# A change to a kernel

A Trainium2 kernel in raw Bass. Each change is traced through the code before it is run; then its result is given, and at the end why.

## The inputs

The reference program's inputs, by name, type and shape:

~~~text
L0_attn_x: float32 [4, 4096, 512]
L0_attn_Wq: float32 [512, 512]
L0_attn_bq: float32 [512]
L0_attn_Wk: float32 [512, 512]
L0_attn_bk: float32 [512]
L0_attn_Wv: float32 [512, 512]
L0_attn_bv: float32 [512]
L0_attn_Wo: float32 [512, 512]
L0_attn_bo: float32 [512]
L0_ffn_weight: float32 [512, 512]
L0_ffn_bias: float32 [512]
~~~

## The kernel

This version passes the check below. Parts that the changes do not touch are left out, as marked.

~~~python
from contextlib import ExitStack
import concourse.bass as bass
from concourse import mybir
F32 = mybir.dt.float32
F32R = mybir.dt.float32r
FP8 = mybir.dt.float8e4
ALU = mybir.AluOpType
ACT = mybir.ActivationFunctionType
AX_X = mybir.AxisListType.X
P = 128
NSEQ, LEN, D = 4, 4096, 512
HEADS, DH = 16, 32
G = D // P
HPG = P // DH
TILES = LEN // P
ROWS = NSEQ * P
BLOCK = 32
NBLK = D // BLOCK
FP6_MAX = 7.5
MX_EPS = 1e-30
DEN_EPS = 1e-6
LN_EPS = 1e-5
FP8_SHIFT = 64.0
SEG = 4 + P
CARRY = 3
W0, W1, W2 = range(3)
BANK_ORDER = [
# ... lines 28 to 34 left out
BANK_OF = dict(BANK_ORDER)
STAGES = [stage for stage, _ in BANK_ORDER]
def tile_of(stage):
    name, n = stage
    if name in ("xd", "f") or stage == ("o", 3):
        return -1
    return 1 if name == "x" else 0
def count(tile, n, per=4):
    return tile * per + n + 1
def build(nc, x, wq, wk, wv, wo, wf, bq, bk, bv, bo, bf, consts, out):
    ctx = ExitStack()
    with ctx:
        def sb(name, shape, dt=F32):
            return ctx.enter_context(nc.sbuf_tensor(name, shape, dt))
        def ps(name, shape):
            return ctx.enter_context(nc.psum_tensor(name, shape, F32))
        def sem(name):
            return ctx.enter_context(nc.semaphore(name))
# ... lines 53 to 68 left out
        x_in = sb("x_in", [P, NSEQ, D])
# ... lines 70 to 73 left out
        KT = sb("KT", [P, G, NSEQ, SEG])
        QT = sb("QT", [P, G, ROWS])
        V = sb("V", [P, NSEQ, D])
        kc = sb("kc", [P, G, NSEQ, SEG])
# ... lines 78 to 82 left out
        A = sb("A", [P, HPG, G, P])
        S = sb("S", [P, NSEQ, G, DH])
# ... lines 85 to 87 left out
        x_res = sb("x_res", [P, NSEQ, D])
        o_buf = sb("o_buf", [P, 2, D])
        q8 = sb("q8", [P, NSEQ, D], FP8)
        amax = sb("amax", [P, NSEQ, NBLK])
# ... lines 92 to 100 left out
        F_PLACE = [0, 1, 0, 2]
        f_out = [f_buf[:, 0, :], f_buf[:, 1, :], f_buf[:, 0, :], xd[:]]
        norms = ("x", "o", "r", "f")
        bn = {n: sb(f"bn_{n}", [P, NSEQ, 6]) for n in norms}
# ... lines 105 to 164 left out
        seen = {n: sem(f"seen_{n}") for n in norms}
# ... lines 166 to 169 left out
        scanned = sem("scanned")
        kc_set = sem("kc_set")
# ... lines 172 to 188 left out
        rstd_set = {n: sem(f"rstd_set_{n}") for n in norms}
# ... lines 190 to 193 left out
        STAGE = {"k": V[:], "q": QT[:], "v": past_att[:].rearrange("p b j t -> p b (j t)"),
                 "o": kc[:].rearrange("p g b t -> p (g b t)")[:, 0:G * D].rearrange("p (g d) -> p g d", g=G)}
        W_DRAM = {"k": wk, "q": wq, "v": wv, "o": wo}
        W_ORDER = "kqov"
        N_SMALL = 7
# ... lines 199 to 201 left out
        def wait_apart(engine, semaphore, value):
            engine.wait_ge(semaphore, value)
            engine.sem_inc(passed, 1)
        def bank(stage):
            return work[BANK_OF[stage]]
        def by_group(flat):
            return flat.rearrange("p (g t) -> p g t", g=G)
        def had_before(stage, here, before):
            at = STAGES.index(stage)
            for back in range(1, at + len(STAGES) + 1):
                turns, other = (at - back) // len(STAGES), STAGES[(at - back) % len(STAGES)]
                if BANK_OF[other] == BANK_OF[stage] and tile_of(other) in (before if turns else here):
                    return other, turns
            return None
        def take(engine, i, stage, here, before):
            found = had_before(stage, here, before)
            if found is None:
                return
            other, turns = found
            reader, per = freed[other[0]]
            engine.wait_ge(reader, count(i + turns + tile_of(other), other[1], per))
        def tokens(t, g):
            return t[:, g, :, SEG - P:SEG]
        def by_seq(flat):
            return flat.rearrange("p (b t) -> p b t", b=NSEQ)
        def kcq(ops, g):
            return ops.tensor_tensor(tokens(kc, g), tokens(kc, g), by_seq(QT[:, g, :]), ALU.mult)
        block = ctx.enter_context(nc.Block())
        @block.sync
        def _(sp):
            for s in f_place_free:
                sp.sem_inc(s, 16)
            def load_x(tile, b):
                if not (isinstance(tile, int) and tile == 0):
                    sp.wait_ge(xn_set, count(tile - 1, b))
                sp.dma_start(x_in[:, b, :], x[b, bass.ts(tile, P), :]).then_inc(x_in_loaded[b], 16)
            def load_res(tile, b):
                if isinstance(tile, int) and tile == 0:
                    sp.wait_ge(sel_set, 1)
                else:
                    sp.wait_ge(out_set, count(tile - 1, b))
                sp.dma_start(x_res[:, b, :], x[b, bass.ts(tile, P), :]).then_inc(x_res_loaded[b], 16)
            def store(tile, b):
                sp.wait_ge(out_set, count(tile, b))
                sp.dma_start(out[b, bass.ts(tile, P), :], f_out[b]).then_inc(f_place_free[F_PLACE[b]], 16)
            def turn(i, prev, cur, nxt):
                for b in range(NSEQ):
                    if nxt:
                        load_x(i + 1, b)
                for b in range(NSEQ):
                    if prev:
                        store(i - 1, b)
                    if cur:
                        load_res(i, b)
            def load(dst, src, signal):
                sp.dma_start(dst, src).then_inc(signal, 16)
            load_x(0, 0)
            load_x(0, 1)
# ... lines 260 to 283 left out
        def _(pe):
            def product3(dst, st_hi, st_lo, mv_hi, mv_lo):
                for c in range(G):
                    nc.tensor.matmul(dst, st_hi(c), mv_hi(c), start=(c == 0), stop=False)
                    nc.tensor.matmul(dst, st_hi(c), mv_lo(c), start=False, stop=False)
                    last = nc.tensor.matmul(dst, st_lo(c), mv_hi(c), start=False, stop=(c == G - 1))
                return last
            def by_feature(m, g):
                cols = slice(g * P, (g + 1) * P)
                return product3(score_bank[g][:].rearrange("p g t -> p (g t)"),
                                lambda c: w_hi[m][:, c, cols], lambda c: w_lo[m][:, c, cols],
                                lambda c: xT_hi[:, c, :], lambda c: xT_lo[:, c, :])
            def by_row(m, b, hi, lo, cols):
                return product3(bank((m, b))[:], lambda c: hi[:, c, cols], lambda c: lo[:, c, cols],
                                lambda c: w_hi[m][:, c, :], lambda c: w_lo[m][:, c, :])
            def transposes(stage, src):
                for g in range(G):
                    last = nc.tensor.transpose(bank(stage)[:, g * P:(g + 1) * P], src(g), ident[:])
                return last
            def wf_transposes(g):
                if g < 2:
                    pe.wait_ge(wf_quantised, 4)
                else:
                    pe.wait_ge(wf_lo_set, g - 1)
                for c in range(G):
                    last = nc.tensor.transpose(wf_bank[g % 2][:, c * P:(c + 1) * P], A[:, c, g, :], ident[:])
                last.then_inc(wf_tr, 1)
            def weights(i, m):
                if isinstance(i, int) and i == 0:
                    pe.wait_ge(w_lo_set, 1 + W_ORDER.index(m))
            def turn(i, here, before):
                prev, cur, nxt = -1 in here, 0 in here, 1 in here
                first = isinstance(i, int) and i == 0
                def k(g):
                    if cur:
                        if g == 0:
                            pe.wait_ge(xT_set, count(i, 3))
                            weights(i, "k")
                        by_feature("k", g).then_inc(k_mm, 1)
                def q(g):
                    if cur:
                        pe.wait_ge(k_set, count(i, g))
                        weights(i, "q")
                        by_feature("q", g).then_inc(q_mm, 1)
                def v(b):
                    if cur:
                        take(pe, i, ("v", b), here, before)
                        if first and b == 0:
                            pe.wait_ge(wf_lo_set, G)
                        weights(i, "v")
                        by_row("v", b, xT_hi, xT_lo, slice(b * P, (b + 1) * P)).then_inc(v_mm, 1)
                def denominators():
                    if cur:
                        take(pe, i, ("den", 0), here, before)
                        if first:
                            pe.wait_ge(small_loaded, 16 * N_SMALL)
                        pe.wait_ge(kcq_set[0], count(i, 1, 2))
                        pe.wait_ge(kcq_set[1], count(i, 1, 2))
                        for g in range(G):
                            for b in range(NSEQ):
                                last = nc.tensor.matmul(bank(("den", 0))[b * DH:(b + 1) * DH, 0:P], den_sel[:, g, :],
                                                        kc[:, g, b, SEG - P:SEG], start=(g == 0), stop=(g == G - 1))
                        last.then_inc(den_mm, 1)
                def spread():
                    if cur:
                        if first:
                            pe.wait_ge(sel_set, 1)
                        pe.wait_ge(rden_set, count(i, 0, 1))
                        for g in range(G):
                            for b in range(NSEQ):
                                rows = slice(b * DH, (b + 1) * DH)
                                last = nc.tensor.matmul(score_bank[b][:, g, :], bc_sel[rows, g, :], rden[rows, :],
                                                        start=True, stop=True)
                                if g == G - 1:
                                    last.then_inc(bc_mm, 1)
# ... lines 359 to 370 left out
                def kn(b):
                    if cur:
                        take(pe, i, ("kn", b), here, before)
                        transposes(("kn", b), lambda g: KT[:, g, b, SEG - P:SEG]).then_inc(kn_tr, 1)
                def past_products():
                    if cur:
# ... lines 377 to 413 left out
                def x_transposes(b):
                    if nxt:
                        take(pe, i, ("x", b), here, before)
                        pe.wait_ge(xn_set, count(i + 1, b))
                        transposes(("x", b), lambda g: xn[:, g * P:(g + 1) * P]).then_inc(x_tr, 1)
                def o(tile, b):
                    take(pe, i, ("o", b), here, before)
                    pe.wait_ge(oT_set, count(tile, b))
                    weights(i, "o")
                    by_row("o", b, oT_hi, oT_lo, slice(0, P)).then_inc(o_mm, 1)
                def xd_transposes(b):
                    if prev:
                        take(pe, i, ("xd", b), here, before)
                        pe.wait_ge(xd_set, count(i - 1, b))
                        transposes(("xd", b), lambda g: xd[:, g * P:(g + 1) * P]).then_inc(xd_tr, 1)
                def f(b):
                    if prev:
                        take(pe, i, ("f", b), here, before)
                        pe.wait_ge(xdT_set, count(i - 1, b))
                        by_row("f", b, xdT_hi[b % 2], xdT_lo[b % 2], slice(0, P)).then_inc(f_mm, 1)
                k(0)
                if prev:
                    o(i - 1, 3)
                xd_transposes(0)
# ... lines 438 to 445 left out
                xd_transposes(2)
                if first:
                    wf_transposes(0)
                    wf_transposes(1)
                q(2)
                q(3)
                if first:
                    wf_transposes(2)
                    wf_transposes(3)
# ... lines 455 to 506 left out
        def _(act):
            def high(m):
                act.wait_ge(w_loaded[m], 16)
                nc.scalar.copy(w_hi[m][:], STAGE[m]).then_inc(w_hi_set, 1)
            def wf_high(g):
                act.wait_ge(wf_tr, g + 1)
                nc.scalar.copy(w_hi["f"][:, g, :], wf_bank[g % 2][:]).then_inc(wf_hi_set, 1)
            def selectors():
                act.wait_ge(small_loaded, 16 * N_SMALL)
                nc.scalar.copy(bc_sel[:].rearrange("p g c -> p (g c)"), x_res[:, 0, :]).then_inc(sel_set, 1)
            def x_hi(tile, b):
                act.wait_ge(x_tr, count(tile, b))
                nc.scalar.copy(xT_hi[:, :, b * P:(b + 1) * P], by_group(bank(("x", b))[:])).then_inc(xT_hi_set, 1)
            def norm(tile, n, b, dst, src):
                act.wait_ge(rstd_set[n], count(tile, b))
                return nc.scalar.activation(dst, src, ACT.Identity, bias=shift[n][:, b:b + 1],
                                            scale=rs[n][:, b:b + 1])
            def x_norm(tile, b):
                if b > 0:
                    act.wait_ge(x_tr, count(tile, b - 1))
                elif not (isinstance(tile, int) and tile == 0):
                    act.wait_ge(x_tr, count(tile - 1, 3))
                norm(tile, "x", b, xn[:], x_in[:, b, :]).then_inc(xn_set, 1)
            def turn(i, prev, cur, nxt):
                first = isinstance(i, int) and i == 0
                def clamped_exp(m, g, mm, added, clamped, exp_done):
                    minus_bias = {"q": minus_bias_q, "k": minus_bias_k}[m]
                    act.wait_ge(mm, count(i, g))
                    if added is not None:
                        act.wait_ge(*added)
                    y = score_bank[g][:].rearrange("p g t -> p (g t)")
                    nc.scalar.activation(exp_t[:, g % 2, :], y, ACT.Relu, bias=minus_bias[:, g:g + 1],
                                         scale=-1.0).then_inc(clamped, 1)
                    act.wait_ge(clamped, count(i, g))
                    nc.scalar.activation(exp_t[:, g % 2, :], exp_t[:, g % 2, :], ACT.Exp,
                                         scale=-1.0).then_inc(exp_done, 1)
                def k(g):
                    if cur:
                        if g >= 2:
                            added = (k_set, count(i, g - 2))
                        elif first:
                            added = None
                        else:
                            added = (q_set, count(i - 1, g + 2))
                        clamped_exp("k", g, k_mm, added, k_clamped, k_exp)
                def q(g):
                    if cur:
                        added = (q_set, count(i, g - 2)) if g >= 2 else (k_set, count(i, g + 2))
                        clamped_exp("q", g, q_mm, added, q_clamped, q_exp)
                def kn(b):
                    if cur:
                        act.wait_ge(kn_tr, count(i, b))
                        if b > 0:
                            act.wait_ge(st_mm, count(i, b - 1))
                        elif not first:
                            act.wait_ge(st_mm, count(i - 1, NSEQ - 1))
                        nc.scalar.copy(Kn[:], bank(("kn", b))[:]).then_inc(kn_set, 1)
                def o_hi(b):
                    if cur:
                        act.wait_ge(att_mm, count(i, b))
                        nc.scalar.copy(oT_hi[:], by_group(bank(("att", b))[:])).then_inc(oT_hi_set, 1)
                def past(j):
                    if cur:
                        act.wait_ge(past_mm, count(i, 0, 1))
                        nc.scalar.copy(past_att[:, :, j, :], score_bank[j][:]).then_inc(past_set, 1)
                def seed(b):
                    if cur:
                        take(act, i, ("att", b), {0}, set())
                        if b == 0:
                            act.wait_ge(past_set, count(i, HPG - 1))
                        nc.scalar.copy(bank(("att", b))[:],
                                       past_att[:, b, :, :].rearrange("p j t -> p (j t)")).then_inc(seeded, 1)
                def state():
                    if cur:
                        act.wait_ge(st_mm, count(i, NSEQ - 1))
                        nc.scalar.copy(S[:], state_bank[:]).then_inc(s_set, 1)
                def o_norm(tile, b):
                    norm(tile, "o", b, o_buf[:, b % 2, :], o_buf[:, b % 2, :]).then_inc(o_normed, 1)
                def r_norm(tile, b):
                    norm(tile, "r", b, o_buf[:, b % 2, :], x_res[:, b, :]).then_inc(r_normed, 1)
                def xd_hi(b):
                    if prev:
                        act.wait_ge(xd_tr, count(i - 1, b))
                        nc.scalar.copy(xdT_hi[b % 2], by_group(bank(("xd", b))[:])).then_inc(xdT_hi_set, 1)
                def f_norm(b):
                    if prev:
                        norm(i - 1, "f", b, f_out[b], f_out[b]).then_inc(f_normed, 1)
                k(0)
                if first:
                    high("q")
                if prev:
                    r_norm(i - 1, 1)
                    o_norm(i - 1, 2)
                xd_hi(0)
                k(1)
                if first:
                    high("o")
                if prev:
                    o_norm(i - 1, 3)
                k(2)
                if prev:
                    r_norm(i - 1, 2)
                k(3)
                if first:
                    high("v")
                xd_hi(1)
                if prev:
                    r_norm(i - 1, 3)
                f_norm(0)
                q(0)
                q(1)
                xd_hi(2)
                if first:
                    wf_high(0)
                    wf_high(1)
                f_norm(1)
                q(2)
                q(3)
                if first:
                    wf_high(2)
                    wf_high(3)
                    selectors()
                xd_hi(3)
                if nxt:
                    x_norm(i + 1, 0)
                kn(0)
# ... lines 633 to 636 left out
                f_norm(3)
                if nxt:
                    x_hi(i + 1, 0)
                    x_norm(i + 1, 1)
                o_hi(0)
                kn(1)
                seed(1)
                if nxt:
                    x_hi(i + 1, 1)
                    x_norm(i + 1, 2)
# ... lines 647 to 650 left out
                seed(2)
                if nxt:
                    x_hi(i + 1, 2)
                    x_norm(i + 1, 3)
# ... lines 655 to 658 left out
                seed(3)
                if nxt:
                    x_hi(i + 1, 3)
                if cur:
# ... lines 663 to 665 left out
            for b in range(NSEQ):
                x_norm(0, b)
                x_hi(0, b)
                if b == 1:
                    high("k")
            act.wait_ge(minus_set, 1)
            turn(0, False, True, True)
            with act.Fori(1, TILES - 1) as i:
                turn(i, True, True, True)
            turn(TILES - 1, True, True, False)
            turn(TILES, True, False, False)
        @block.vector
        def _(dve):
            def low(m):
                dve.wait_ge(w_hi_set, 1 + W_ORDER.index(m))
                nc.vector.tensor_tensor(w_lo[m][:], STAGE[m], w_hi[m][:].bitcast(F32),
                                        ALU.subtract).then_inc(w_lo_set, 1)
                dve.wait_ge(w_lo_set, 1 + W_ORDER.index(m))
            def wf_low(g):
                dve.wait_ge(wf_hi_set, 1 + g)
                nc.vector.tensor_tensor(w_lo["f"][:, g, :], wf_bank[g % 2][:], w_hi["f"][:, g, :].bitcast(F32),
                                        ALU.subtract).then_inc(wf_lo_set, 1)
            def quantise_wf():
                dve.wait_ge(wf_loaded, 16)
                wf_blocks = A[:].rearrange("p j g t -> p (j g t)").rearrange("p (n k) -> p n k", k=BLOCK)
                w8 = q8[:].rearrange("p b d -> p (b d)").rearrange("p (n k) -> p n k", k=BLOCK)
                wide = [P, G * NBLK, BLOCK]
                nc.vector.tensor_reduce(w_amax[:], wf_blocks, AX_X, ALU.max,
                                        apply_absolute_value=True).then_inc(wf_quantised, 1)
                dve.wait_ge(wf_quantised, 1)
                ws = xs[:].rearrange("p b n -> p (b n)")
                rws = rxs[:].rearrange("p b n -> p (b n)")
                nc.vector.tensor_scalar(ws, w_amax[:], FP8_SHIFT / FP6_MAX, FP8_SHIFT * MX_EPS,
                                        ALU.mult, ALU.max).then_inc(wf_quantised, 1)
                dve.wait_ge(wf_quantised, 2)
                nc.vector.reciprocal(rws, ws).then_inc(wf_quantised, 1)
                dve.wait_ge(wf_quantised, 3)
                nc.vector.tensor_tensor(w8, wf_blocks, rws.unsqueeze(2).to_broadcast(wide), ALU.mult,
                                        saturate=False).then_inc(w8_set, 1)
                dve.wait_ge(w8_set, 1)
                nc.vector.tensor_tensor(wf_blocks, w8, ws.unsqueeze(2).to_broadcast(wide),
                                        ALU.mult).then_inc(wf_quantised, 1)
            def stats(tile, n, b, src):
                nc.vector.bn_stats(bn[n][:, b, :], src).then_inc(seen[n], 1)
                wait_apart(dve, seen[n], count(tile, b))
                nc.vector.bn_aggr(mv[n][:, b, :], bn[n][:, b, :]).then_inc(joined[n], 1)
                dve.wait_ge(joined[n], count(tile, b))
                nc.vector.tensor_scalar(ve[n][:, b:b + 1], mv[n][:, b, 1:2], LN_EPS, None,
                                        ALU.add).then_inc(var_set[n], 1)
            def x_stats(tile, b):
                dve.wait_ge(x_in_loaded[b], 16 * count(tile, 0, 1))
                stats(tile, "x", b, x_in[:, b, :])
            def x_lo(tile, b):
                dve.wait_ge(xT_hi_set, count(tile, b))
                cols = slice(b * P, (b + 1) * P)
                nc.vector.tensor_tensor(xT_lo[:, :, cols], by_group(bank(("x", b))[:]),
                                        xT_hi[:, :, cols].bitcast(F32), ALU.subtract).then_inc(xT_set, 1)
            def turn(i, prev, cur, nxt):
                first = isinstance(i, int) and i == 0
                def phi(dst, g, bias_plus_1, exp_done, done):
                    dve.wait_ge(exp_done, count(i, g))
                    nc.vector.scalar_tensor_tensor(dst, by_seq(score_bank[g][:].rearrange("p g t -> p (g t)")),
                                                   bias_plus_1[:, g:g + 1], by_seq(exp_t[:, g % 2, :]),
                                                   ALU.add, ALU.max).then_inc(done, 1)
                def phi_k(g):
                    if cur:
                        phi(tokens(KT, g), g, bias_k_plus_1, k_exp, k_set)
                def phi_q(g):
                    if cur:
                        phi(by_seq(QT[:, g, :]), g, bias_q_plus_1, q_exp, q_set)
                def scan(g):
                    if cur:
                        dve.wait_ge(k_set, count(i, g))
                        if first and g == 0:
                            dve.wait_ge(carry_zeroed, 1)
                            dve.wait_ge(seq_set, 2)
                        nc.vector.tensor_tensor_scan(kc[:, g, :, :].rearrange("p b t -> p (b t)"),
                                                     in_seq[:].rearrange("p b t -> p (b t)"),
                                                     KT[:, g, :, :].rearrange("p b t -> p (b t)"),
                                                     0.0, ALU.mult, ALU.add).then_inc(scanned, 1)
                        dve.wait_ge(scanned, count(i, g))
                        nc.vector.tensor_copy(KT[:, g, :, CARRY], kc[:, g, :, SEG - 1]).then_inc(kc_set, 1)
                def product(g):
                    if cur:
                        dve.wait_ge(q_set, count(i, g))
                        dve.wait_ge(kc_set, count(i, g))
                        kcq(nc.vector, g).then_inc(kcq_set[1], 1)
                def v_bias(b):
                    if cur:
                        dve.wait_ge(v_mm, count(i, b))
                        nc.vector.tensor_tensor(V[:, b, :], bank(("v", b))[:], bias_v[:], ALU.add).then_inc(v_set, 1)
                def invert():
                    if cur:
                        dve.wait_ge(den_mm, count(i, 0, 1))
                        nc.vector.tensor_scalar(den[:], bank(("den", 0))[:, 0:P], DEN_EPS, None,
                                                ALU.max).then_inc(den_clamped, 1)
                        dve.wait_ge(den_clamped, count(i, 0, 1))
                        nc.vector.reciprocal(rinv[:], den[:]).then_inc(den_inverted, 1)
                        dve.wait_ge(den_inverted, count(i, 0, 1))
                        nc.vector.tensor_copy(rinv_hi[:], rinv[:]).then_inc(rden_hi_set, 1)
                        dve.wait_ge(rden_hi_set, count(i, 0, 1))
                        nc.vector.scalar_tensor_tensor(rden[:], rinv_hi[:].bitcast(F32), minus_low[:, 0:1], rinv[:],
                                                       ALU.mult, ALU.add).then_inc(rden_set, 1)
                def divide(b):
                    if cur:
                        dve.wait_ge(bc_mm, count(i, b))
                        cols = slice(b * P, (b + 1) * P)
                        nc.vector.tensor_tensor(QT[:, :, cols], score_bank[b][:], QT[:, :, cols],
                                                ALU.mult).then_inc(qn_set, 1)
                def mask(b):
                    if cur:
                        for j in range(HPG):
                            dve.wait_ge(score_mm, count(i, b * HPG + j, 16))
                            nc.vector.tensor_tensor(A[:, j, :, :], score_bank[j][:],
                                                    causal[:].unsqueeze(1).to_broadcast([P, G, P]),
                                                    ALU.mult).then_inc(a_set, 1)
                def o_lo(b):
                    if cur:
                        dve.wait_ge(oT_hi_set, count(i, b))
                        nc.vector.tensor_tensor(oT_lo[:], by_group(bank(("att", b))[:]), oT_hi[:].bitcast(F32),
                                                ALU.subtract).then_inc(oT_set, 1)
                def o_bias(tile, b):
                    dve.wait_ge(o_mm, count(tile, b))
                    if b >= 2:
                        dve.wait_ge(q8_set, count(tile, b - 2))
                    nc.vector.tensor_tensor(o_buf[:, b % 2, :], bank(("o", b))[:], bias_o[:],
                                            ALU.add).then_inc(o_biased, 1)
                    dve.wait_ge(o_biased, count(tile, b))
                    stats(tile, "o", b, o_buf[:, b % 2, :])
                def r_stats(tile, b):
                    dve.wait_ge(r_set, count(tile, b))
                    stats(tile, "r", b, x_res[:, b, :])
                def quantise(tile, b):
                    z = o_buf[:, b % 2, :]
                    zb = z.rearrange("p (n k) -> p n k", k=BLOCK)
                    dve.wait_ge(r_normed, count(tile, b))
                    nc.vector.tensor_reduce(amax[:, b, :], zb, AX_X, ALU.max,
                                            apply_absolute_value=True).then_inc(amax_set, 1)
                    dve.wait_ge(amax_set, count(tile, b))
                    nc.vector.tensor_scalar(xs[:, b, :], amax[:, b, :], FP8_SHIFT / FP6_MAX, FP8_SHIFT * MX_EPS,
                                            ALU.mult, ALU.max).then_inc(xs_set, 1)
                    dve.wait_ge(xs_set, count(tile, b))
                    nc.vector.reciprocal(rxs[:, b, :], xs[:, b, :]).then_inc(rxs_set, 1)
                    wait_apart(dve, rxs_set, count(tile, b))
                    nc.vector.tensor_tensor(q8[:, b, :].rearrange("p (n k) -> p n k", k=BLOCK), zb,
                                            rxs[:, b, :].unsqueeze(2).to_broadcast([P, NBLK, BLOCK]),
                                            ALU.mult, saturate=False).then_inc(q8_set, 1)
                def xd_lo(b):
                    if prev:
                        dve.wait_ge(xdT_hi_set, count(i - 1, b))
                        nc.vector.tensor_tensor(xdT_lo[b % 2], by_group(bank(("xd", b))[:]),
                                                xdT_hi[b % 2].bitcast(F32), ALU.subtract).then_inc(xdT_set, 1)
                def f_bias(b):
                    if prev:
                        dve.wait_ge(f_mm, count(i - 1, b))
                        if b < 3:
                            stores = (i - 1) * F_PLACE.count(F_PLACE[b]) + b // 2
                            dve.wait_ge(f_place_free[F_PLACE[b]], 16 * (1 + stores))
                        nc.vector.tensor_tensor(f_out[b], bank(("f", b))[:], bias_f[:], ALU.add).then_inc(f_biased, 1)
                def f_stats(b):
                    if prev:
                        dve.wait_ge(f_biased, count(i - 1, b))
                        stats(i - 1, "f", b, f_out[b])
                phi_k(0)
                if first:
                    low("q")
                if prev:
                    quantise(i - 1, 1)
                xd_lo(0)
                if prev:
                    o_bias(i - 1, 3)
                phi_k(1)
                if first:
                    low("o")
                if prev:
                    r_stats(i - 1, 2)
                scan(0)
                phi_k(2)
                if first:
                    quantise_wf()
                if prev:
                    r_stats(i - 1, 3)
                f_bias(0)
                f_stats(0)
                scan(1)
                if prev:
                    quantise(i - 1, 2)
                phi_k(3)
                xd_lo(1)
                scan(2)
                if prev:
                    quantise(i - 1, 3)
                phi_q(0)
                scan(3)
                if nxt:
                    x_stats(i + 1, 0)
                phi_q(1)
                f_bias(1)
                f_stats(1)
                xd_lo(2)
                if first:
                    wf_low(0)
                    wf_low(1)
                    low("v")
                if nxt:
                    x_stats(i + 1, 1)
                phi_q(2)
                product(2)
                if nxt:
                    x_stats(i + 1, 2)
                phi_q(3)
                product(3)
                if first:
                    wf_low(2)
                    wf_low(3)
                    dve.wait_ge(small_loaded, 16 * N_SMALL)
                f_bias(2)
                xd_lo(3)
                v_bias(0)
                invert()
                f_stats(2)
                f_bias(3)
                for b in range(NSEQ):
                    divide(b)
                f_stats(3)
                v_bias(1)
                if nxt:
                    x_stats(i + 1, 3)
                v_bias(2)
                mask(0)
                v_bias(3)
                if nxt:
                    x_lo(i + 1, 0)
                o_lo(0)
                mask(1)
                if cur:
                    o_bias(i, 0)
                if nxt:
                    x_lo(i + 1, 1)
                o_lo(1)
                mask(2)
                if cur:
                    r_stats(i, 0)
                    o_bias(i, 1)
                if nxt:
                    x_lo(i + 1, 2)
                o_lo(2)
                mask(3)
                if nxt:
                    x_lo(i + 1, 3)
                if cur:
                    quantise(i, 0)
                o_lo(3)
                if cur:
                    o_bias(i, 2)
                    r_stats(i, 1)
            for b in range(NSEQ):
                x_stats(0, b)
            x_lo(0, 0)
            x_lo(0, 1)
            dve.wait_ge(qk_bias_loaded, 16 * 2)
            nc.vector.tensor_scalar(bias_q_plus_1[:], bias_q[:], 1.0, None, ALU.add)
            nc.vector.tensor_scalar(bias_k_plus_1[:], bias_k[:], 1.0, None, ALU.add)
            nc.vector.tensor_scalar(minus_bias_q[:], bias_q[:], -1.0, None, ALU.mult)
            nc.vector.tensor_scalar(minus_bias_k[:], bias_k[:], -1.0, None, ALU.mult).then_inc(minus_set, 1)
            low("k")
            x_lo(0, 2)
# ... lines 933 to 939 left out
        def _(pool):
            def rstd(tile, n, b):
                pool.wait_ge(var_set[n], count(tile, b))
                nc.gpsimd.tensor_tensor(rs[n][:, b:b + 1], ve[n][:, b:b + 1], minus_half[:],
                                        ALU.pow).then_inc(rs_set[n], 1)
                wait_apart(pool, rs_set[n], count(tile, b))
                nc.gpsimd.tensor_scalar(shift[n][:, b:b + 1], mv[n][:, b, 0:1], rs[n][:, b:b + 1], -1.0,
                                        ALU.mult, ALU.mult).then_inc(rstd_set[n], 1)
            def turn(i, prev, cur, nxt):
                def residual(tile, b):
                    pool.wait_ge(x_res_loaded[b], 16 * count(tile, 0, 1))
                    pool.wait_ge(o_normed, count(tile, b))
                    nc.gpsimd.tensor_tensor(x_res[:, b, :], x_res[:, b, :], o_buf[:, b % 2, :],
                                            ALU.add).then_inc(r_set, 1)
                def dequantise(tile, b):
                    if b > 0:
                        pool.wait_ge(xd_tr, count(tile, b - 1))
                    else:
                        pool.wait_ge(f_place_free[2], 16 * (tile + 1))
                    wait_apart(pool, q8_set, count(tile, b))
                    nc.gpsimd.tensor_tensor(xd[:].rearrange("p (n k) -> p n k", k=BLOCK),
                                            q8[:, b, :].rearrange("p (n k) -> p n k", k=BLOCK),
                                            xs[:, b, :].unsqueeze(2).to_broadcast([P, NBLK, BLOCK]),
                                            ALU.mult).then_inc(xd_set, 1)
                def product(g):
                    if cur:
                        pool.wait_ge(kc_set, count(i, g))
                        pool.wait_ge(q_set, count(i, g))
                        kcq(nc.gpsimd, g).then_inc(kcq_set[0], 1)
                def output(b):
                    if prev:
                        pool.wait_ge(f_normed, count(i - 1, b))
                        nc.gpsimd.tensor_tensor(f_out[b], f_out[b], x_res[:, b, :],
                                                ALU.add).then_inc(out_set, 1)
                if prev:
                    residual(i - 1, 2)
                    dequantise(i - 1, 1)
                    rstd(i - 1, "o", 3)
                    rstd(i - 1, "r", 2)
                    residual(i - 1, 3)
                    rstd(i - 1, "r", 3)
                    rstd(i - 1, "f", 0)
                    dequantise(i - 1, 2)
                output(0)
                if prev:
                    dequantise(i - 1, 3)
                product(0)
                if nxt:
                    rstd(i + 1, "x", 0)
                product(1)
                if prev:
                    rstd(i - 1, "f", 1)
                if nxt:
                    rstd(i + 1, "x", 1)
                output(1)
                if nxt:
                    rstd(i + 1, "x", 2)
                if prev:
                    rstd(i - 1, "f", 2)
                output(2)
                if prev:
                    rstd(i - 1, "f", 3)
                if nxt:
                    rstd(i + 1, "x", 3)
                output(3)
                if cur:
                    rstd(i, "o", 0)
                    residual(i, 0)
                    rstd(i, "r", 0)
                    rstd(i, "o", 1)
                    residual(i, 1)
                    dequantise(i, 0)
                    rstd(i, "o", 2)
                    rstd(i, "r", 1)
            nc.gpsimd.memset(in_seq[:], 1.0).then_inc(seq_set, 1)
            pool.wait_ge(seq_set, 1)
            nc.gpsimd.memset(in_seq[:, :, 0:SEG - P], 0.0)
            nc.gpsimd.memset(KT[:, :, :, 0:SEG - P], 0.0).then_inc(carry_zeroed, 1)
            nc.gpsimd.memset(minus_half[:], -0.5)
            nc.gpsimd.memset(rinv[:], 0.0).then_inc(seq_set, 1)
            pool.wait_ge(seq_set, 2)
            for b in range(NSEQ):
                rstd(0, "x", b)
            pool.wait_ge(w_lo_set, 1 + W_ORDER.index("v"))
            nc.gpsimd.memset(S[:], 0.0).then_inc(state_zeroed, 1)
# ... lines 1025 to 1029 left out
def shape_constants(np):
# ... lines 1031 to 1035 left out
    for p in range(P):
# ... lines 1037 to 1041 left out
        low[p] = -1.0 if s >= HEADS else 0.0
    return np.concatenate([ident, causal, gather.reshape(P, -1), spread.reshape(P, -1), low], axis=1)
def kernel(L0_attn_x, L0_attn_Wq, L0_attn_bq, L0_attn_Wk, L0_attn_bk, L0_attn_Wv, L0_attn_bv,
           L0_attn_Wo, L0_attn_bo, L0_ffn_weight, L0_ffn_bias):
# ... lines 1046 to 1048 left out
    def input_major(w):
        return np.ascontiguousarray(np.asarray(w).T.reshape(G, P, D).transpose(1, 0, 2))
    def by_head_in_group(w):
        return np.ascontiguousarray(np.asarray(w).T.reshape(G, HPG, DH, D).transpose(0, 2, 1, 3).reshape(P, HPG, D))
    def row(v):
        return np.asarray(v).reshape(1, D)
    def by_group(v):
        return np.ascontiguousarray(np.asarray(v).reshape(G, P).T)
    arrays = {
        "x": np.ascontiguousarray(L0_attn_x),
# ... lines 1059 to 1066 left out
    args = [nc.dram_tensor(f"in_{n}", a.shape, F32, kind="ExternalInput").ap() for n, a in arrays.items()]
    out = nc.dram_tensor("out", (NSEQ, LEN, D), F32, kind="ExternalOutput").ap()
    build(nc, *args, out)
    r = run_bass_kernel_spmd(nc, [{f"in_{n}": a for n, a in arrays.items()}], core_ids=[0])
    return r.results[0]["out"]
~~~

## The check

Each version is built for the chip and then run in the instruction-level simulator with its race detector on. The run must end, and the outputs must be finite and agree with the reference within bounds. A version can fail by a data race, a semaphore race, a deadlock, NaN or inf, wrong values, a read of memory that it has not written, or a refusal by the build. The simulator fills memory that was never written with NaN and refuses most reads of bytes that still belong to an earlier tile.

## Change 1, to the kernel above

~~~diff
--- before.py
+++ after.py
@@ -553,6 +553,10 @@
                     if cur:
                         added = (q_set, count(i, g - 2)) if g >= 2 else (k_set, count(i, g + 2))
                         clamped_exp("q", g, q_mm, added, q_clamped, q_exp)
+                def carry(g):
+                    if cur:
+                        act.wait_ge(scanned, count(i, g))
+                        nc.scalar.copy(KT[:, g, :, CARRY], kc[:, g, :, SEG - 1]).then_inc(kc_set, 1)
                 def kn(b):
                     if cur:
                         act.wait_ge(kn_tr, count(i, b))
@@ -609,17 +613,21 @@
                 k(3)
                 if first:
                     high("v")
+                carry(0)
                 xd_hi(1)
                 if prev:
                     r_norm(i - 1, 3)
+                carry(1)
                 f_norm(0)
                 q(0)
+                carry(2)
                 q(1)
                 xd_hi(2)
                 if first:
                     wf_high(0)
                     wf_high(1)
                 f_norm(1)
+                carry(3)
                 q(2)
                 q(3)
                 if first:
@@ -705,16 +713,18 @@
                 dve.wait_ge(w8_set, 1)
                 nc.vector.tensor_tensor(wf_blocks, w8, ws.unsqueeze(2).to_broadcast(wide),
                                         ALU.mult).then_inc(wf_quantised, 1)
-            def stats(tile, n, b, src):
-                nc.vector.bn_stats(bn[n][:, b, :], src).then_inc(seen[n], 1)
+            def join(tile, n, b):
+                if n == "x" and not (isinstance(tile, int) and tile == 0):
+                    dve.wait_ge(rstd_set[n], count(tile - 1, b))
                 wait_apart(dve, seen[n], count(tile, b))
                 nc.vector.bn_aggr(mv[n][:, b, :], bn[n][:, b, :]).then_inc(joined[n], 1)
+            def widen(tile, n, b):
                 dve.wait_ge(joined[n], count(tile, b))
                 nc.vector.tensor_scalar(ve[n][:, b:b + 1], mv[n][:, b, 1:2], LN_EPS, None,
                                         ALU.add).then_inc(var_set[n], 1)
-            def x_stats(tile, b):
+            def x_seen(tile, b):
                 dve.wait_ge(x_in_loaded[b], 16 * count(tile, 0, 1))
-                stats(tile, "x", b, x_in[:, b, :])
+                nc.vector.bn_stats(bn["x"][:, b, :], x_in[:, b, :]).then_inc(seen["x"], 1)
             def x_lo(tile, b):
                 dve.wait_ge(xT_hi_set, count(tile, b))
                 cols = slice(b * P, (b + 1) * P)
@@ -736,15 +746,15 @@
                 def scan(g):
                     if cur:
                         dve.wait_ge(k_set, count(i, g))
-                        if first and g == 0:
+                        if not first:
+                            dve.wait_ge(kc_set, count(i - 1, g))
+                        elif g == 0:
                             dve.wait_ge(carry_zeroed, 1)
                             dve.wait_ge(seq_set, 2)
                         nc.vector.tensor_tensor_scan(kc[:, g, :, :].rearrange("p b t -> p (b t)"),
                                                      in_seq[:].rearrange("p b t -> p (b t)"),
                                                      KT[:, g, :, :].rearrange("p b t -> p (b t)"),
                                                      0.0, ALU.mult, ALU.add).then_inc(scanned, 1)
-                        dve.wait_ge(scanned, count(i, g))
-                        nc.vector.tensor_copy(KT[:, g, :, CARRY], kc[:, g, :, SEG - 1]).then_inc(kc_set, 1)
                 def product(g):
                     if cur:
                         dve.wait_ge(q_set, count(i, g))
@@ -754,11 +764,13 @@
                     if cur:
                         dve.wait_ge(v_mm, count(i, b))
                         nc.vector.tensor_tensor(V[:, b, :], bank(("v", b))[:], bias_v[:], ALU.add).then_inc(v_set, 1)
-                def invert():
+                def clamp():
                     if cur:
                         dve.wait_ge(den_mm, count(i, 0, 1))
                         nc.vector.tensor_scalar(den[:], bank(("den", 0))[:, 0:P], DEN_EPS, None,
                                                 ALU.max).then_inc(den_clamped, 1)
+                def invert():
+                    if cur:
                         dve.wait_ge(den_clamped, count(i, 0, 1))
                         nc.vector.reciprocal(rinv[:], den[:]).then_inc(den_inverted, 1)
                         dve.wait_ge(den_inverted, count(i, 0, 1))
@@ -790,24 +802,27 @@
                         dve.wait_ge(q8_set, count(tile, b - 2))
                     nc.vector.tensor_tensor(o_buf[:, b % 2, :], bank(("o", b))[:], bias_o[:],
                                             ALU.add).then_inc(o_biased, 1)
+                def o_seen(tile, b):
                     dve.wait_ge(o_biased, count(tile, b))
-                    stats(tile, "o", b, o_buf[:, b % 2, :])
-                def r_stats(tile, b):
+                    nc.vector.bn_stats(bn["o"][:, b, :], o_buf[:, b % 2, :]).then_inc(seen["o"], 1)
+                def r_seen(tile, b):
                     dve.wait_ge(r_set, count(tile, b))
-                    stats(tile, "r", b, x_res[:, b, :])
-                def quantise(tile, b):
-                    z = o_buf[:, b % 2, :]
-                    zb = z.rearrange("p (n k) -> p n k", k=BLOCK)
+                    nc.vector.bn_stats(bn["r"][:, b, :], x_res[:, b, :]).then_inc(seen["r"], 1)
+                def blocks(b):
+                    return o_buf[:, b % 2, :].rearrange("p (n k) -> p n k", k=BLOCK)
+                def greatest(tile, b):
                     dve.wait_ge(r_normed, count(tile, b))
-                    nc.vector.tensor_reduce(amax[:, b, :], zb, AX_X, ALU.max,
+                    nc.vector.tensor_reduce(amax[:, b, :], blocks(b), AX_X, ALU.max,
                                             apply_absolute_value=True).then_inc(amax_set, 1)
+                def scale(tile, b):
                     dve.wait_ge(amax_set, count(tile, b))
                     nc.vector.tensor_scalar(xs[:, b, :], amax[:, b, :], FP8_SHIFT / FP6_MAX, FP8_SHIFT * MX_EPS,
                                             ALU.mult, ALU.max).then_inc(xs_set, 1)
                     dve.wait_ge(xs_set, count(tile, b))
                     nc.vector.reciprocal(rxs[:, b, :], xs[:, b, :]).then_inc(rxs_set, 1)
+                def quantise(tile, b):
                     wait_apart(dve, rxs_set, count(tile, b))
-                    nc.vector.tensor_tensor(q8[:, b, :].rearrange("p (n k) -> p n k", k=BLOCK), zb,
+                    nc.vector.tensor_tensor(q8[:, b, :].rearrange("p (n k) -> p n k", k=BLOCK), blocks(b),
                                             rxs[:, b, :].unsqueeze(2).to_broadcast([P, NBLK, BLOCK]),
                                             ALU.mult, saturate=False).then_inc(q8_set, 1)
                 def xd_lo(b):
@@ -822,14 +837,16 @@
                             stores = (i - 1) * F_PLACE.count(F_PLACE[b]) + b // 2
                             dve.wait_ge(f_place_free[F_PLACE[b]], 16 * (1 + stores))
                         nc.vector.tensor_tensor(f_out[b], bank(("f", b))[:], bias_f[:], ALU.add).then_inc(f_biased, 1)
-                def f_stats(b):
+                def f_seen(b):
                     if prev:
                         dve.wait_ge(f_biased, count(i - 1, b))
-                        stats(i - 1, "f", b, f_out[b])
+                        nc.vector.bn_stats(bn["f"][:, b, :], f_out[b]).then_inc(seen["f"], 1)
                 phi_k(0)
                 if first:
                     low("q")
                 if prev:
+                    greatest(i - 1, 1)
+                    scale(i - 1, 1)
                     quantise(i - 1, 1)
                 xd_lo(0)
                 if prev:
@@ -838,89 +855,155 @@
                 if first:
                     low("o")
                 if prev:
-                    r_stats(i - 1, 2)
+                    o_seen(i - 1, 3)
+                    r_seen(i - 1, 2)
+                    join(i - 1, "o", 3)
                 scan(0)
+                if prev:
+                    widen(i - 1, "o", 3)
+                    join(i - 1, "r", 2)
                 phi_k(2)
+                if prev:
+                    widen(i - 1, "r", 2)
                 if first:
                     quantise_wf()
                 if prev:
-                    r_stats(i - 1, 3)
+                    r_seen(i - 1, 3)
                 f_bias(0)
-                f_stats(0)
+                if prev:
+                    join(i - 1, "r", 3)
+                f_seen(0)
+                if prev:
+                    widen(i - 1, "r", 3)
                 scan(1)
                 if prev:
+                    join(i - 1, "f", 0)
+                    greatest(i - 1, 2)
+                    widen(i - 1, "f", 0)
+                    scale(i - 1, 2)
+                phi_k(3)
+                if prev:
                     quantise(i - 1, 2)
-                phi_k(3)
                 xd_lo(1)
                 scan(2)
                 if prev:
+                    greatest(i - 1, 3)
+                    scale(i - 1, 3)
+                phi_q(0)
+                if prev:
                     quantise(i - 1, 3)
-                phi_q(0)
                 scan(3)
-                if nxt:
-                    x_stats(i + 1, 0)
                 phi_q(1)
                 f_bias(1)
-                f_stats(1)
+                f_seen(1)
                 xd_lo(2)
                 if first:
                     wf_low(0)
                     wf_low(1)
                     low("v")
-                if nxt:
-                    x_stats(i + 1, 1)
+                if prev:
+                    join(i - 1, "f", 1)
+                    widen(i - 1, "f", 1)
                 phi_q(2)
                 product(2)
                 if nxt:
-                    x_stats(i + 1, 2)
+                    x_seen(i + 1, 0)
                 phi_q(3)
+                if nxt:
+                    join(i + 1, "x", 0)
                 product(3)
+                if nxt:
+                    widen(i + 1, "x", 0)
                 if first:
                     wf_low(2)
                     wf_low(3)
                     dve.wait_ge(small_loaded, 16 * N_SMALL)
                 f_bias(2)
                 xd_lo(3)
+                f_seen(2)
                 v_bias(0)
+                if prev:
+                    join(i - 1, "f", 2)
+                clamp()
+                if prev:
+                    widen(i - 1, "f", 2)
                 invert()
-                f_stats(2)
                 f_bias(3)
-                for b in range(NSEQ):
-                    divide(b)
-                f_stats(3)
+                f_seen(3)
+                divide(0)
+                divide(1)
+                divide(2)
+                divide(3)
+                if prev:
+                    join(i - 1, "f", 3)
                 v_bias(1)
-                if nxt:
-                    x_stats(i + 1, 3)
+                if prev:
+                    widen(i - 1, "f", 3)
+                if nxt:
+                    x_seen(i + 1, 1)
                 v_bias(2)
+                if nxt:
+                    join(i + 1, "x", 1)
                 mask(0)
+                if nxt:
+                    widen(i + 1, "x", 1)
                 v_bias(3)
                 if nxt:
                     x_lo(i + 1, 0)
+                    x_seen(i + 1, 2)
                 o_lo(0)
+                if nxt:
+                    join(i + 1, "x", 2)
+                    x_seen(i + 1, 3)
+                    join(i + 1, "x", 3)
+                    widen(i + 1, "x", 3)
                 mask(1)
+                if nxt:
+                    widen(i + 1, "x", 2)
                 if cur:
                     o_bias(i, 0)
                 if nxt:
                     x_lo(i + 1, 1)
+                if cur:
+                    o_seen(i, 0)
                 o_lo(1)
+                if cur:
+                    join(i, "o", 0)
                 mask(2)
                 if cur:
-                    r_stats(i, 0)
+                    widen(i, "o", 0)
                     o_bias(i, 1)
+                    r_seen(i, 0)
+                    o_seen(i, 1)
+                    join(i, "r", 0)
                 if nxt:
                     x_lo(i + 1, 2)
+                if cur:
+                    widen(i, "r", 0)
+                    join(i, "o", 1)
+                    widen(i, "o", 1)
                 o_lo(2)
                 mask(3)
                 if nxt:
                     x_lo(i + 1, 3)
                 if cur:
+                    greatest(i, 0)
+                    scale(i, 0)
                     quantise(i, 0)
                 o_lo(3)
                 if cur:
                     o_bias(i, 2)
-                    r_stats(i, 1)
+                    o_seen(i, 2)
+                    r_seen(i, 1)
+                    join(i, "o", 2)
+                    join(i, "r", 1)
+                    widen(i, "o", 2)
+                    widen(i, "r", 1)
             for b in range(NSEQ):
-                x_stats(0, b)
+                x_seen(0, b)
+            for b in range(NSEQ):
+                join(0, "x", b)
+                widen(0, "x", b)
             x_lo(0, 0)
             x_lo(0, 1)
             dve.wait_ge(qk_bias_loaded, 16 * 2)
@@ -984,24 +1067,22 @@
                 if prev:
                     dequantise(i - 1, 3)
                 product(0)
+                product(1)
+                if prev:
+                    rstd(i - 1, "f", 1)
+                output(1)
                 if nxt:
                     rstd(i + 1, "x", 0)
-                product(1)
-                if prev:
-                    rstd(i - 1, "f", 1)
-                if nxt:
-                    rstd(i + 1, "x", 1)
-                output(1)
-                if nxt:
-                    rstd(i + 1, "x", 2)
                 if prev:
                     rstd(i - 1, "f", 2)
                 output(2)
                 if prev:
                     rstd(i - 1, "f", 3)
-                if nxt:
+                output(3)
+                if nxt:
+                    rstd(i + 1, "x", 1)
+                    rstd(i + 1, "x", 2)
                     rstd(i + 1, "x", 3)
-                output(3)
                 if cur:
                     rstd(i, "o", 0)
                     residual(i, 0)
~~~

### Trace

1. The diff, hunk by hunk.
 - ACT gains `carry(g)`: waits `scanned`, copies `kc[:, g, :, SEG - 1]` into `KT[:, g, :, CARRY]`, increments `kc_set`.
 - ACT `turn` calls carry(0) to carry(3) around `xd_hi(1)`, `f_norm(0)`, `q(0)` and `f_norm(1)`.
 - DVE `stats` splits into a bare `bn_stats`, `join` (`bn_aggr`, with a new `rstd_set` wait for "x") and `widen` (writes `ve`, increments `var_set`).
 - `scan` loses the copy and gains a wait on `kc_set`.
 - `invert` splits off `clamp`.
 - `o_bias`, `r_stats`, `f_stats` and `quantise` split into pieces.
 - DVE `turn` is reordered; Pool moves its "x" `rstd` calls and `output` calls.

2. Carry on ACT: is the copy ordered with all users of its bytes? The scan increments `scanned` on completion and `act.wait_ge(scanned, count(i, g))` precedes the copy. Turn 0: carry(0) waits for 1, carry(3) for 4. The next scan of g reads `KT` CARRY and rewrites `kc`; `dve.wait_ge(kc_set, count(i - 1, g))` gives 1 for i=1, g=0 and 4 for g=3. The in-place products overwrite column SEG-1 of `kc`; both DVE and Pool `product` wait `kc_set >= count(i, g)`. `phi_k` writes only tokens 4 to 131, not column 3. For i=0 the CARRY column comes from the memset behind `carry_zeroed`. Both operands are SBUF fp32, legal for ACT. These waits close the place.

3. Does the carry placement close a cycle? ACT carry(0) follows k(3), whose `added` is k_set count(i,1); DVE scan(0) comes before phi_k(2), so neither side is stuck. carry(1) needs scan(1), which on DVE follows f_seen(0) and widen "r" 3; those need Pool's residual 3 and `f_mm`, neither behind carry(1). carry(2) sits after q(0); scan(2) needs xd_lo(1), hence xd_hi(1), earlier on ACT. carry(3) follows f_norm(1), which needs `rstd_set["f"]` from Pool after product(1); product(1) needs kc_set count(i,1) and q_set count(i,1), that is carry(1) and phi_q(1), with q(1) ahead of f_norm(1). DVE widen "f" 1 stands before phi_q(2), which needs q(2) after carry(3). No cycle in the printed lines.

4. The `join` waits and counts: do several `bn_stats` in flight confuse them? Prologue: x_seen 0 to 3 raise `seen["x"]` to 4, then join(0,"x",0) waits for 1, which holds. In a turn x_seen(i+1,2), join 2, x_seen 3, join 3 keep increments in b order. All increments of `seen` and `joined` come from DVE, whose queue the Trainium skill describes as strict FIFO. For "x", `rstd_set` count(tile-1, b) protects `mv` from being overwritten before Pool's `shift` reads it. `joined` is incremented in order 0,1,2,3 for x, o, r and f.

5. `var_set` counts positions too: `rstd` waits `pool.wait_ge(var_set[n], count(tile, b))` and then reads `ve[n][:, b:b + 1]`. So widen must run in b order for each norm.
 - "o": 0, 1 and 2 in turn i, 3 in the next: in order.
 - "r": 0 and 1, then 2 and 3 in the next turn: in order.
 - "f": 0, 1, 2, 3: in order.
 - "x": widen 0 after product(3), widen 1 after mask(0); then the new lines read `join(i + 1, "x", 2)`, `x_seen(i + 1, 3)`, `join(i + 1, "x", 3)`, `widen(i + 1, "x", 3)`, then `mask(1)`, then `widen(i + 1, "x", 2)`. Here 3 goes before 2.

6. Turn 0 by hand. The prologue leaves `var_set["x"]` at 4. In turn 0, tile 1: widen 0 brings 5, widen 1 brings 6, widen 3 brings 7 while writing `ve["x"][:, 3:4]`, and after mask(1) widen 2 brings 8 while writing `ve["x"][:, 2:3]`. Pool's `rstd(1, "x", 2)` waits for count(1, 2) = 1*4+2+1 = 7. That is met by widen 3. It then reads `ve["x"][:, 2:3]`, which still holds tile 0's variance, or is being rewritten.

7. Is there another line that orders this Pool read after widen 2? Pool before it: output(3) (prev only, absent in turn 0) and rstd x 1, which waits 6. Its own `wait_apart` is on `rs_set`, raised by its own instruction. Nothing Pool waits on there lies after widen 2 on DVE. In the reverse direction, does widen 2 wait until Pool has read? Its only wait is `joined["x"]` count(1,2) = 7, and join 2 waits only for rstd of tile 0. mask(1) waits `score_mm` from PE; nothing printed makes those scores depend on tile 1's rstd 2, and ACT's x_norm(1,2), which does depend on it, comes after x_hi(1,1) and does not gate widen 2. So read and write of `ve["x"][:, 2]` are unordered both ways.

8. How would it be seen? `mask(1)` holds four tensor_tensor operations of 512 elements behind PE waits, so Pool will normally read first and take tile 0's variance, giving tile 1 sequence 2 a wrong scale. Yet the detector works on ordering, and the pair is unordered whatever the timing. The wait itself is not ambiguous: all increments come from DVE in program order, so the seventh is always widen 3; that is not a semaphore race. The middle trips (i=1: widen 3 brings 11, rstd waits 11) repeat it. The last turn with nxt false does not run it.

9. The remaining places. `clamp` and `invert` still chain through `den_clamped`. `o_seen` waits `o_biased`; o_bias(i,1) then o_seen(i,1) match count 2 in turn 0. `scale` waits `amax_set`, `quantise` waits `rxs_set`. `f_seen` waits `f_biased`. In turn 0 Pool's rstd x 1 to 3 come after product(1) with no output calls; DVE reaches widen 1 after mask(0) without needing them. `x_lo(i + 1, 0)` needs only x_hi 0, which needs rstd x 0. These hold.

10. Weighing: the carry move and the splits hold under their waits, but widening "x" 3 before "x" 2 lets a counting wait release Pool onto column 2 of `ve["x"]` too early. It arises in turn 0 on every schedule as an unordered read and write, before any output is compared, and wrong values would be the later symptom. The forecast is a data race on `ve["x"][:, 2:3]`.

Verdict before the run: it fails with a data race (chance of passing: 3 in 100).

### Result

The version failed with a data race.

~~~text
RaceCondition: Single-core race (core 0)
READ(ve_x) without proper synchronization with prior op WRITE(ve_x) which is DVE instruction #81, but this READ is only synchronized with DVE instructions through #76.
Prior Instruction I-2911 : DVE TensorScalarPtr wait:S[joined_x]>=7 out=[dt.float32@ve_x_set+2:[[4, 128], [1, 1]]] in=[dt.float32@mv_x_set+5:[[8, 128], [1, 1]], 0.00001] op0=AluOpType.add reverse0=False op1=AluOpType.bypass reverse1=False apply_transpose=False is_tensor_scalar_addr=False is_scalar_tensor_tensor=False is_tensor_tensor_scan=False negate_second_output=False  update:S[var_set_x]++1
Current Instruction I-3760 :  PL TensorTensor wait:S[var_set_x]>=7 out=[dt.float32@rs_x_set+2:[[4, 128], [1, 1]]] in=[dt.float32@ve_x_set+2:[[4, 128], [1, 1]], dt.float32@minus_half_set:[[1, 128], [1, 1]]] op=AluOpType.pow  update:S[rs_set_x]++1
~~~

## Trying a fix

Steps 5 to 7 found this fault. DVE instruction #76 is `widen(i + 1, "x", 3)`, four masks follow, and #81 is `widen(i + 1, "x", 2)`, with `joined_x` >= 7. Pool's `var_set_x` >= 7 is met by #76, yet it reads `ve_x_set+2`.

~~~diff
--- before.py
+++ after.py
@@ -957,8 +957,7 @@
                     x_seen(i + 1, 3)
                     join(i + 1, "x", 3)
+                    widen(i + 1, "x", 2)
                     widen(i + 1, "x", 3)
                 mask(1)
-                if nxt:
-                    widen(i + 1, "x", 2)
                 if cur:
                     o_bias(i, 0)
~~~

The seventh increment of `var_set["x"]` now comes from the write of column 2 and the eighth from column 3, in every turn. Both `joined` counts are raised by the joins just above, and no wait on PE now stands between them and the writes, so no new cycle arises. The other norms already widen in order. The remaining risk is a second fault, hidden so far, in the moved carry or in left-out lines. Chance of passing: 90 in 100.

The patched version passed the check.

The pass agrees with that order and shows no second fault; the run was not made on a chip. The patch cures the fault and keeps the carry and the splits; it gives up only the place of `widen(i + 1, "x", 2)` behind `mask(1)`. The forecast's "in every turn" is wrong: the seventh increment belongs to turn 0, the eleventh to the turn i=1, and a turn with `nxt` false has none.

## Why change 1 failed

The rule comes from the code: `rstd` waits with `pool.wait_ge(var_set[n], count(tile, b))`, so a bare count stands for a column, and that holds only if `widen` runs in b order. The earlier kernel kept that order because `stats` did all three operations for one b before the next and was called in b order for each norm. A chip could be harmed: the released read can take tile 0's variance, because widen 2 stands behind `mask(1)` (not run).

The trace in hindsight. The verdict was right. Steps 5 and 6 decided it, by the order of `widen` per norm and by the count, and both hold.

Step 7's remark that the scores do not depend on tile 1's rstd 2 rests partly on left-out score lines. Its "join 2 waits only for rstd of tile 0" leaves out `join`'s wait on `seen["x"]`; DVE raises that semaphore itself, so the verdict is not touched. Step 8's "Pool will normally read first" is a guess about timing. The message settles that nothing orders the read after widen 2. The patched version keeps the carry move, so the pass also bears on steps 2 and 3, for the simulated runs.

To carry over. When a chain is split and its pieces are interleaved, check for each counting semaphore that the increments still come in the index order that the waiter's `count(tile, b)` assumes, or that another wait orders each access that the count no longer covers.
